# Sharing the one-hot construction for the degree count between the Vector engine and GpSimd

A Trainium2 kernel in raw Bass, reviewed for correctness before it was run.

## The reference

~~~python
import numpy as np
import jax
import jax.numpy as jnp
def _softmax(x, axis=-1):
    return jax.nn.softmax(x, axis=axis)
def _gelu(x):
    return jax.nn.gelu(x, approximate=True)
def _silu(x):
    return jax.nn.silu(x)
def _sigmoid(x):
    return jax.nn.sigmoid(x)
def _layernorm(x, axis=-1, eps=1e-05):
    m = jnp.mean(x, axis=axis, keepdims=True)
    v = jnp.var(x, axis=axis, keepdims=True)
    return (x - m) / jnp.sqrt(v + eps)
def _scatter_add(tgt, idx, src, axis=0):
    return tgt.at[idx].add(src)
def _segment_sum(src, seg, n):
    return jax.ops.segment_sum(src, seg, n)
kernel_name = 'mk_gnn_resnorm_d1_gnn_r8_fce729'
def setup_inputs(seed: int=0):
    np.random.seed(seed)
    _w = jnp.asarray
    def _rec_inputs():
        import jax
        import jax.numpy as jnp
        _gk = jax.random.key(seed)
        x = -8.776e-05 + 1 * jax.random.normal(jax.random.fold_in(_gk, 1), (6250, 512), jnp.float32)
        _s = jax.random.randint(jax.random.fold_in(_gk, 2), (50000,), 0, 6250, jnp.int32)
        _d = jax.random.randint(jax.random.fold_in(_gk, 3), (50000,), 0, 6250, jnp.int32)
        _loop = jnp.arange(6250, dtype=jnp.int32)
        src = jnp.concatenate([_s, _d, _loop])
        dst = jnp.concatenate([_d, _s, _loop])
        _o = jnp.argsort(dst, stable=True)
        src = src[_o]
        dst = dst[_o]
        return (x, src, dst)
    x, src, dst = _rec_inputs()
    def _L0_gnn_setup():
        import jax, jax.numpy as jnp
        import numpy as np
        N_NODES = 1250
        N_EDGES = 20000
        D_IN = 512
        D_HID = 512
        D_OUT = 512
        def _gcn_norm(edge_index, n_nodes):
            loop = jnp.arange(n_nodes, dtype=edge_index.dtype)
            src = jnp.concatenate([edge_index[0], loop])
            dst = jnp.concatenate([edge_index[1], loop])
            deg = jax.ops.segment_sum(jnp.ones_like(dst, dtype=jnp.float32), dst, num_segments=n_nodes)
            dinv = jnp.where(deg > 0, jax.lax.rsqrt(jnp.maximum(deg, 1.0)), 0.0)
            norm = dinv[src] * dinv[dst]
            return (src, dst, norm)
        def _gcn_conv(x, W, b, src, dst, norm, n_nodes):
            xw = x @ W
            msg = xw[src] * norm[:, None]
            out = jax.ops.segment_sum(msg, dst, num_segments=n_nodes)
            return out + b
        key = jax.random.key(seed)
        ks = jax.random.split(key, 8)
        x = jax.random.normal(ks[0], (N_NODES, D_IN), dtype=jnp.float32)
        edge_index = jax.random.randint(ks[1], (2, N_EDGES), 0, N_NODES, dtype=jnp.int64)
        def glorot(k, fan_in, fan_out):
            s = jnp.sqrt(6.0 / (fan_in + fan_out))
            return jax.random.uniform(k, (fan_in, fan_out), dtype=jnp.float32, minval=-s, maxval=s)
        W1 = glorot(ks[2], D_IN, D_HID)
        W2 = glorot(ks[3], D_HID, D_OUT)
        W3 = glorot(ks[4], D_OUT, D_OUT)
        b1 = jnp.zeros((D_HID,), jnp.float32)
        b2 = jnp.zeros((D_OUT,), jnp.float32)
        b3 = jnp.zeros((D_OUT,), jnp.float32)
        return {'x': x, 'edge_index': edge_index, 'W1': W1, 'b1': b1, 'W2': W2, 'b2': b2, 'W3': W3, 'b3': b3}
    _L0_gnn_all = _L0_gnn_setup()
    _L0_gnn_in = {k: v for k, v in _L0_gnn_all.items() if k in ('W1', 'b1', 'W2', 'b2', 'W3', 'b3')}
    del _L0_gnn_all
    return {'x': x, 'src': src, 'dst': dst, 'L0_gnn_W1': _L0_gnn_in['W1'], 'L0_gnn_b1': _L0_gnn_in['b1'], 'L0_gnn_W2': _L0_gnn_in['W2'], 'L0_gnn_b2': _L0_gnn_in['b2'], 'L0_gnn_W3': _L0_gnn_in['W3'], 'L0_gnn_b3': _L0_gnn_in['b3']}
def reference(x, src, dst, L0_gnn_W1, L0_gnn_b1, L0_gnn_W2, L0_gnn_b2, L0_gnn_W3, L0_gnn_b3):
    import jax
    import jax.numpy as jnp
    def _L0_gnn_ref(x, edge_index, W1, b1, W2, b2, W3, b3):
        import jax, jax.numpy as jnp
        import numpy as np
        N_NODES = 1250
        N_EDGES = 20000
        D_IN = 512
        D_HID = 512
        D_OUT = 512
        def _gcn_norm(edge_index, n_nodes):
            loop = jnp.arange(n_nodes, dtype=edge_index.dtype)
            src = jnp.concatenate([edge_index[0], loop])
            dst = jnp.concatenate([edge_index[1], loop])
            deg = jax.ops.segment_sum(jnp.ones_like(dst, dtype=jnp.float32), dst, num_segments=n_nodes)
            dinv = jnp.where(deg > 0, jax.lax.rsqrt(jnp.maximum(deg, 1.0)), 0.0)
            norm = dinv[src] * dinv[dst]
            return (src, dst, norm)
        def _gcn_conv(x, W, b, src, dst, norm, n_nodes):
            xw = x @ W
            msg = xw[src] * norm[:, None]
            out = jax.ops.segment_sum(msg, dst, num_segments=n_nodes)
            return out + b
        n = x.shape[0]
        src, dst, norm = _gcn_norm(edge_index, n)
        h = _gcn_conv(x, W1, b1, src, dst, norm, n)
        h = _gcn_conv(h, W2, b2, src, dst, norm, n)
        h = _gcn_conv(h, W3, b3, src, dst, norm, n)
        return h
    edge_index = jnp.stack([src, dst])
    x = _layernorm(x + _L0_gnn_ref(x, edge_index, L0_gnn_W1, L0_gnn_b1, L0_gnn_W2, L0_gnn_b2, L0_gnn_W3, L0_gnn_b3), axis=-1)
    return x
_drawn_inputs = setup_inputs
def setup_inputs(seed=0):
    import zlib
    import numpy as np
    out = dict(_drawn_inputs(seed))
    spreads = {'L0_gnn_b1': (0.0, 0.1), 'L0_gnn_b2': (0.0, 0.1), 'L0_gnn_b3': (0.0, 0.1)}
    factors = {}
    for name, (base, spread) in spreads.items():
        noise = np.random.default_rng([zlib.crc32(name.encode()), seed]).standard_normal(out[name].shape)
        drawn = base * np.exp(spread * noise) if base else spread * noise
        out[name] = jnp.asarray(drawn.astype(out[name].dtype))
    for name, factor in factors.items():
        out[name] = (out[name] * factor).astype(out[name].dtype)
    return out
~~~

## The kernel before

This version passed the check below.

Parts that the change does not touch are left out, as marked.

~~~python
from contextlib import ExitStack
import concourse.bass as bass
from concourse import mybir
F32 = mybir.dt.float32
I32 = mybir.dt.int32
BF16 = mybir.dt.bfloat16
ALU = mybir.AluOpType
ACT = mybir.ActivationFunctionType
AX = mybir.AxisListType
P = 128
EPS = 1e-5
LAYERS = 3
CPQ = 4
QUADS = 4
CPS = CPQ * QUADS
GPS = 2
SPARE = 8 * P
LOW = 16
COUNTS = 8
def gcn_three_layers_resnorm(nc, x, src, dst, W1, b1, W2, b2, W3, b3, out):
    N, D = x.shape
    E = src.shape[0]
    FB = D // P
    TILES = -(-N // P)
    LAST = N - (TILES - 1) * P
    STEPS = -(-E // (P * CPS))
    GROUPS = STEPS * GPS
    CHUNKS = STEPS * CPS
    ROW_BLOCKS = -(-CHUNKS // P)
    COLS = ROW_BLOCKS * P
    FULL_ROWS = E // P
    FULL_BLOCKS = FULL_ROWS // P
    TAIL_ROWS = FULL_ROWS - FULL_BLOCKS * P
    TAIL_EDGES = E - FULL_ROWS * P
    X_BATCH = 4
    X_BATCHES = (TILES - 1) // X_BATCH
    LN_STEPS = 6
    W_STEPS = 4 * FB + 4
    CPG = CPS // GPS
    GPB = GROUPS // COUNTS
    CPB = GPB * CPG
    MIDS = 2 * P // LOW
    PADS = CHUNKS - -(-E // P)
    def lag_of(i):
        return 1 - (SPARE * N + i * P * (E - CPS * N)) // -(E * P)
    LAGS = sorted({lag_of(i) for i in range(STEPS)})
    PARTS = [(lag, min(i for i in range(STEPS) if lag_of(i) == lag),
              1 + max(i for i in range(STEPS) if lag_of(i) == lag)) for lag in LAGS]
    LOOP_TILES = STEPS - LAGS[-1]
    CONSTS = 7 + len(PARTS)
    assert LAGS == list(range(LAGS[0], LAGS[-1] + 1)) and [lag_of(i) for i in range(STEPS)] == sorted(map(lag_of, range(STEPS)))
    assert all(b - a > 2 for lag, a, b in PARTS) and PARTS[0][2] > LAGS[0] + 1 and LOOP_TILES == TILES - 2
    assert D == 512 and STEPS % 2 == 0 and LAST < P and TAIL_EDGES and PADS <= CPQ - 3
    assert (TILES - 1) % X_BATCH == 0 and FULL_BLOCKS + 1 == ROW_BLOCKS
    assert GROUPS % COUNTS == 0 and COUNTS % 2 == 0 and GPB * MIDS <= 256
    y_dram = [nc.dram_tensor(f"y{l}_dram", [N, D], F32, kind="Internal").ap() for l in range(LAYERS)]
    with ExitStack() as ctx:
        def sb(name, shape, dt):
            return ctx.enter_context(nc.sbuf_tensor(name, shape, dt))
        def sem(name):
            return ctx.enter_context(nc.semaphore(name))
# ... lines 62 to 95 left out
        SPLIT = (0, 1, 1, 2)
        SPLIT_QUADS = sum(n > 0 for n in SPLIT)
# ... lines 98 to 127 left out
        lists = carve(CHUNKS)
        low_list, mid_list = (lists[:, l * CHUNKS // 2:(l + 1) * CHUNKS // 2].bitcast(BF16) for l in range(2))
        order_gap = lists
        place_i = lists.bitcast(I32)
# ... lines 132 to 134 left out
        group_first = carve(GROUPS)
        def hots(rows):
            return carve(2 * rows * CPB // 2).bitcast(BF16).rearrange("p (b n c) -> p b n c", b=2, n=rows)
        low_hot = hots(LOW)
        mid_hot = hots(MIDS)
        assert cut[0] <= CPS * D
        counts = tmp[0:LOW, 2 * COLS:2 * COLS + GROUPS * MIDS]
        assert GROUPS * MIDS <= 2 * COLS
        counts_turned = h_sb[0:GROUPS, 0:2 * P]
        tile_hot = h_sb[0:GROUPS, 2 * P:2 * P + 2 * TILES].rearrange("g (k t) -> g k t", k=2)
        tile_col = h_sb[0:GROUPS, 2 * P + 2 * TILES:2 * P + 2 * TILES + 3]
        assert 2 * P + 2 * TILES + 3 <= D and GROUPS <= P
        cut[0] = 0
        any_int = carve(CHUNKS).bitcast(I32)
        any_tile = carve(CHUNKS)
        any_lo_hot = places(CPS, P)
        any_hi_hot = places(CPS, TILES)
        assert cut[0] <= CPS * D
        small = onehot[:, :, :, :].rearrange("p q c n -> p (q c n)")
        b_row = small[:, 0:2 * D].rearrange("p (l d) -> p l d", l=2)
        b_cols = small[:, 2 * D:4 * D].rearrange("p (l d) -> p l d", l=2)
        dst_keep = wT[:, 2:4, :].rearrange("p k n -> p (k n)")[:, 0:CHUNKS]
        dst_off = w23[:, 3, 0:CPS]
        ps = ctx.enter_context(nc.psum_tensor("ps", [P, 8, 512], F32))
        ORDER_BANK, TURN_BANK, PRODUCT_BANK, DEG_BANK = 4, 4, 5, 7
        LAST_TURN_BANK, LAST_PRODUCT_BANK = 6, 2
        GROUP_BANK = 4
        turned = ps[:, :, :].rearrange("p b n -> p (b n)")
        consts_ready = sem("consts_ready")
        pads_ready = sem("pads_ready")
        tail_zeroed = sem("tail_zeroed")
        dst_loaded = sem("dst_loaded")
        src_loaded = sem("src_loaded")
        w_loaded = sem("w_loaded")
        x_all_loaded = sem("x_all_loaded")
        dve_done = sem("dve_done")
        rows_float = sem("rows_float")
        edges_turned = sem("edges_turned")
        dst_ready = sem("dst_ready")
        base_spread = sem("base_spread")
        places_ready = sem("places_ready")
        deg_counted = sem("deg_counted")
        counts_copied = sem("counts_copied")
        counts_back = sem("counts_back")
        counts_ready = sem("counts_ready")
        tile_hot_ready = sem("tile_hot_ready")
        deg_merged = sem("deg_merged")
        deg_ready = sem("deg_ready")
        sqrt_done = sem("sqrt_done")
        dinv_ready = sem("dinv_ready")
        w_step = sem("w_step")
        w_copied = sem("w_copied")
        y0_scaled = sem("y0_scaled")
        y0_stored = sem("y0_stored")
        groups_ready = sem("groups_ready")
        order_checked = sem("order_checked")
        order_summed = sem("order_summed")
        path_known = sem("path_known")
        idx_staged = sem("idx_staged")
        hot_ready = sem("hot_ready")
        gathered = [sem(f"gathered{r}") for r in range(QUADS)]
        last_gathered = [sem(f"last_gathered{k}") for k in range(CPQ)]
        split_high = sem("split_high")
        split_less = sem("split_less")
        split_mid = sem("split_mid")
        split_ready = sem("split_ready")
        summed = sem("summed")
        added = sem("added")
        tile_staged = sem("tile_staged")
        tile_turned = sem("tile_turned")
        turn_copied = sem("turn_copied")
        tile_multiplied = sem("tile_multiplied")
        h_ready = sem("h_ready")
        y_ready = sem("y_ready")
# ... lines 209 to 224 left out
        def run_layer(eng, step, tail):
            for lag, first, end in PARTS:
                if first == 0:
                    for i in range(lag):
                        step(i, None)
                    step(lag, 0)
                    start = lag + 1
                else:
                    step(first, None)
                    start = first + 1
                with eng.Fori(start, min(end, STEPS - 1)) as i:
                    step(i, i - lag)
            step(STEPS - 1, LOOP_TILES - 1)
            tail()
        def run_tiles(eng, work):
            work(0)
            with eng.Fori(1, TILES - 1) as t:
                work(t)
            work(TILES - 1)
# ... lines 244 to 262 left out
        def node_rows(dram, t):
            return dram[bass.ds(P * t, rows_of(t)), :]
        def tile_of(t):
            return acc[:, bass.ds(D * t, D)]
        @block.sync
        def _(sp):
# ... lines 269 to 288 left out
            sp.dma_start(acc[0:LAST, (TILES - 1) * D:TILES * D], x[whole:N, :]).then_inc(x_all_loaded, 16)
            with sp.Fori(0, X_BATCHES) as k:
                sp.wait_ge(y0_scaled, X_BATCH * k + X_BATCH)
                sp.dma_start(y_dram[0][bass.ds(X_BATCH * P * k, X_BATCH * P), :].rearrange("(t p) d -> p t d", p=P),
                             acc[:, bass.ds(X_BATCH * D * k, X_BATCH * D)].rearrange("p (t d) -> p t d", d=D)
                             ).then_inc(y0_stored, 16)
            sp.wait_ge(y0_scaled, TILES)
            sp.dma_start(node_rows(y_dram[0], TILES - 1), acc[0:LAST, (TILES - 1) * D:TILES * D]).then_inc(y0_stored, 16)
            def store(layer, t):
                sp.wait_ge(y_ready, layer * TILES + t + 1)
                sp.dma_start(node_rows(y_dram[layer + 1], t), acc[0:rows_of(t), bass.ds(D * t, D)]).then_inc(y_stored, 16)
            def load_and_finish(t):
                if not is_static(t, 0):
                    sp.wait_ge(ln_step, LN_STEPS * t + (1 - LN_STEPS))
                sp.dma_start(x_sb[0:rows_of(t), :], node_rows(x, t)).then_inc(x_loaded, 16)
                sp.wait_ge(o_ready, t + 1)
                sp.dma_start(node_rows(out, t), row_sb[0:rows_of(t), :]).then_inc(o_stored, 16)
            def tile_work(layer, t):
                if t is not None:
                    if layer < LAYERS - 1:
                        store(layer, t)
                    else:
                        load_and_finish(t)
            def last_tiles(layer):
                for k in range(2):
                    t = LOOP_TILES + k
                    if layer < LAYERS - 1:
                        store(layer, t)
                    else:
                        sp.wait_ge(o_ready, t + 1)
                        sp.dma_start(node_rows(out, t), last_row[k][0:rows_of(t), :]).then_inc(o_stored, 16)
            with order_holds(sp):
                for layer in range(LAYERS):
                    if layer == LAYERS - 1:
                        for k in range(2):
                            t = LOOP_TILES + k
                            sp.dma_start(last_x[k][0:rows_of(t), :], node_rows(x, t)).then_inc(last_x_loaded, 16)
                    run_layer(sp, lambda i, t: tile_work(layer, t), lambda: last_tiles(layer))
            with sp.Else():
                for layer in range(LAYERS):
                    run_tiles(sp, lambda t: tile_work(layer, t))
            sp.wait_ge(o_stored, 16 * TILES)
        @block.gpsimd
        def _(pool):
            pads = slice(FULL_BLOCKS * P, COLS)
            pool.memset(dst_rows[:, pads].bitcast(I32), N).then_inc(pads_ready, 1)
            pool.memset(src_rows[:, pads].bitcast(I32), 0).then_inc(pads_ready, 1)
            pool.memset(ident[:, :], 0.0).then_inc(consts_ready, 1)
            pool.memset(ones[:, :], 1.0).then_inc(consts_ready, 1)
            pool.wait_ge(consts_ready, 2)
            pool.affine_select(out=ident[:, :], in_=ident[:, :], compare_op=ALU.not_equal, fill=1.0, base=0,
                               pattern=[[-1, P]], channel_multiplier=1).then_inc(consts_ready, 1)
            rows = [(place_iota[:, :], 1, P, 0, 0), (tile_iota[:, :], 1, TILES, 0, 0), (own_place[:, :], 1, 1, 0, 1),
                    (tile_first[:, :], P, TILES, 0, 0)]
            rows += [(step_first[:, a:b], P, b - a, P * (a - lag + 1), 0) for lag, a, b in PARTS]
            for row, by, width, base, down in rows:
                pool.iota(row, [[by, width]], base=base, channel_multiplier=down,
                          allow_small_or_imprecise_dtypes=True).then_inc(consts_ready, 1)
            pool.memset(acc[:, (TILES - 1) * D:], 0.0).then_inc(tail_zeroed, 1)
            def rows_stored(layer):
                if layer == 0:
                    pool.wait_ge(y0_stored, 16 * (X_BATCHES + 1))
                else:
                    pool.wait_ge(y_stored, 16 * TILES * layer)
            def gather(layer, s, landed):
                pool.indirect_dma_start(ring[:, s, :], None, y_dram[layer],
                                        bass.IndirectOffsetOnAxis(ap=idx_stage[:, s:s + 1], axis=0),
                                        bounds_check=N - 1, oob_is_err=False).then_inc(landed, 16)
            def gather_step(layer, i):
                for r in range(QUADS):
                    quad = pool.to_reg(layer * STEPS * QUADS + QUADS * i + (r + 1))
                    rows_stored(layer)
                    pool.wait_ge(idx_staged, quad)
                    if is_static(i, STEPS - 1) and r == QUADS - 1:
                        for k in range(CPQ - PADS):
                            gather(layer, r * CPQ + k, last_gathered[k])
                    else:
                        for k in range(CPQ):
                            gather(layer, r * CPQ + k, gathered[r])
            def gather_any(layer, i):
                turn = pool.to_reg(layer * STEPS + 1 + i)
                rows_stored(layer)
                pool.wait_ge(any_staged, turn)
                for s in range(CPS):
                    gather(layer, s, any_gathered)
            with order_holds(pool):
                for layer in range(LAYERS):
                    run_layer(pool, lambda i, t: gather_step(layer, i), lambda: None)
            with pool.Else():
                for layer in range(LAYERS):
                    with pool.Fori(0, STEPS) as i:
                        gather_any(layer, i)
        @block.tensor
        def _(pe):
            def turn_list(rows, at):
                for b in range(ROW_BLOCKS):
                    mm = pe.transpose(turned[:, at + b * P:at + (b + 1) * P], rows[:, b * P:(b + 1) * P], ident[:, :])
                mm.then_inc(edges_turned, 1)
            pe.wait_ge(consts_ready, CONSTS)
            pe.wait_ge(rows_float, 1)
            turn_list(dst_rows, 0)
            pe.wait_ge(dst_ready, 1)
            firsts = dst_f[0:1, 0:CHUNKS:CPG]
            pe.matmul(ps[:, GROUP_BANK, 0:GROUPS], ones[0:1, :], firsts, start=True, stop=True)
            pe.matmul(ps[0:GROUPS, GROUP_BANK, GROUPS:GROUPS + 1], firsts, ones[0:1, 0:1],
                      start=True, stop=True).then_inc(base_spread, 1)
            def count_batch(j, buf):
                pe.wait_ge(places_ready, j + 1)
                for g in range(GPB):
                    for k in range(CPG):
                        mm = pe.matmul(turned[0:LOW, bass.ds(256 * j + g * MIDS, MIDS)], low_hot[:, buf, :, g * CPG + k],
                                       mid_hot[:, buf, :, g * CPG + k], start=(k == 0), stop=(k == CPG - 1),
                                       skip_group_check=True)
                mm.then_inc(deg_counted, 1)
            def merge_counts():
                pe.wait_ge(counts_copied, 1)
                for m in range(MIDS):
                    mm = pe.transpose(ps[0:GROUPS, GROUP_BANK, 256 + m * LOW:256 + (m + 1) * LOW],
                                      counts[:, m:GROUPS * MIDS:MIDS], ident[0:LOW, 0:LOW])
                mm.then_inc(counts_back, 1)
                pe.wait_ge(tile_hot_ready, 1)
                pe.wait_ge(counts_ready, 1)
                for part in range(2):
                    mm = pe.matmul(ps[:, DEG_BANK, 0:TILES], counts_turned[:, part * P:(part + 1) * P], tile_hot[:, part, :],
                                   start=(part == 0), stop=(part == 1))
                mm.then_inc(deg_merged, 1)
            def count_any(j, buf, first, last):
                pe.wait_ge(any_places, j + 1)
                for k in range(CPS):
                    mm = pe.matmul(ps[:, DEG_BANK, 0:TILES], any_lo_hot[:, buf, k, :], any_hi_hot[:, buf, k, :],
                                   start=(first and k == 0), stop=(last and k == CPS - 1), skip_group_check=True)
                mm.then_inc(any_counted, 1)
            at = [0]
            def weight_bank(needs):
                k = at[0]
                at[0] += 1
                if max(needs, k - 1) > 0:
                    pe.wait_ge(w_copied, max(needs, k - 1))
                return ps[:, 5 + k % 2, :]
            def turn_weight(w, j):
                bank = weight_bank(0)
                for i in range(FB):
# ... lines 431 to 437 left out
            def spread_bias(l):
                bank = weight_bank(0)
                for k in range(FB):
                    mm = pe.matmul(bank[:, k * P:(k + 1) * P], b_row[0:1, l, k * P:(k + 1) * P], ones[0:1, :],
                                   start=True, stop=True)
                mm.then_inc(w_step, 1)
            def weight_step(k):
# ... lines 445 to 459 left out
            for k in range(FB):
                weight_step(k)
            with pe.Fori(0, COUNTS // 2) as m:
                for buf in range(2):
                    count_batch(2 * m + buf, buf)
            merge_counts()
            pe.wait_ge(order_checked, 1)
            pe.matmul(ps[0:1, ORDER_BANK, 0:1], broken[:, 0:1], ones[:, 0:1], start=True, stop=True).then_inc(order_summed, 1)
            pe.wait_ge(rows_float, 2)
            turn_list(src_rows, 1024)
            for k in range(FB, W_STEPS):
                weight_step(k)
            def sum_quad(layer, i, r):
# ... lines 473 to 476 left out
                opens, closes = r % GPS == 0, r % GPS == GPS - 1
                if opens and not (layer == 0 and is_static(i, 0)):
                    pe.wait_ge(added, 2 * GPS * i + 2 * (layer * GROUPS + bank + 1 - GPS))
                chunks = CPQ - PADS if last else CPQ
                splits = SPLIT[r] if layer == 0 else 0
                for k in range(splits, chunks):
                    if last and k > 0:
                        pe.wait_ge(last_gathered[k], 16 * (layer + 1))
                    mm = pe.matmul(ps[:, bank, :], onehot[:, r, k, :], ring[:, r * CPQ + k, :],
                                   start=(opens and k == splits), stop=(closes and k == chunks - 1 and not splits),
                                   skip_group_check=True)
                if splits:
                    pe.wait_ge(split_ready, SPLIT_QUADS * i + r)
                    for k in range(splits):
                        for n, rows in enumerate(split_parts[r]):
                            mm = pe.matmul(ps[:, bank, :], split_hot[:, hot_at[r] + k, :], rows[:, k, :], start=False,
                                           stop=(closes and k == splits - 1 and n == 2), skip_group_check=True)
                mm.then_inc(summed, 1)
            def turn_tile(t):
                pe.wait_ge(tile_staged, t + 1)
                if not is_static(t, 0):
                    pe.wait_ge(turn_copied, t)
                for k in range(FB):
                    mm = pe.transpose(ps[:, TURN_BANK, k * P:(k + 1) * P], row_sb[:, k * P:(k + 1) * P], ident[:, :])
                mm.then_inc(tile_turned, 1)
            def multiply_tile(t):
                pe.wait_ge(turn_copied, t + 1)
                if not is_static(t, 0):
                    pe.wait_ge(h_ready, t)
                for k in range(FB):
# ... lines 507 to 509 left out
            def step(layer, i, t):
                sum_quad(layer, i, 0)
                sum_quad(layer, i, 1)
                if layer == 0 and t is not None:
                    turn_tile(t)
                sum_quad(layer, i, 2)
                if layer == 0 and t is not None:
                    multiply_tile(t)
                sum_quad(layer, i, 3)
            def last_tiles(layer):
# ... lines 520 to 522 left out
                for j in range(2):
                    rows = tile_of(LOOP_TILES + j)
                    for k in range(FB):
                        mm = pe.transpose(ps[:, LAST_TURN_BANK + j, k * P:(k + 1) * P], rows[:, k * P:(k + 1) * P], ident[:, :])
                    mm.then_inc(tile_turned, 1)
                for j in range(2):
# ... lines 529 to 543 left out
            with order_holds(pe):
                for layer in range(LAYERS):
                    run_layer(pe, lambda i, t: step(layer, i, t), lambda: last_tiles(layer))
            with pe.Else():
                count_any(0, 0, True, False)
                count_any(1, 1, False, False)
                with pe.Fori(1, STEPS // 2 - 1) as m:
                    for buf in range(2):
                        count_any(2 * m + buf, buf, False, False)
                count_any(STEPS - 2, 0, False, False)
                count_any(STEPS - 1, 1, False, True)
                for layer in range(LAYERS):
                    with pe.Fori(0, STEPS) as i:
                        with pe.Fori(0, TILES) as t:
                            sum_any(layer, i, t)
                    if layer == 0:
                        run_tiles(pe, any_tile_product)
        @block.scalar
        def _(act):
# ... lines 563 to 571 left out
            copy_weights(0, FB)
            act.wait_ge(deg_counted, COUNTS)
            act.copy(counts.rearrange("p (b n) -> p b n", b=COUNTS),
                     turned[0:LOW, 0:256 * COUNTS].rearrange("p (b n) -> p b n", b=COUNTS)[:, :, 0:GPB * MIDS]
                     ).then_inc(counts_copied, 1)
            act.wait_ge(counts_back, 1)
# ... lines 578 to 581 left out
            def stage_rows(t):
                if not is_static(t, 0):
                    act.wait_ge(tile_turned, t)
                act.activation(row_sb[:, :], tile_of(t), ACT.Copy).then_inc(tile_staged, 1)
            def keep_turned(t):
                act.wait_ge(tile_turned, t + 1)
                if not is_static(t, 0):
                    act.wait_ge(tile_multiplied, t)
                act.activation(turned_sb, ps[:, TURN_BANK, :], ACT.Copy).then_inc(turn_copied, 1)
            def scale_rows(layer, t, h=h_sb):
                act.wait_ge(h_ready, layer * TILES + t + 1)
                act.activation(tile_of(t), h[:, :], ACT.Copy, scale=dinv[:, bass.ds(t, 1)]).then_inc(y_ready, 1)
            def std(t):
                act.wait_ge(ln_step, LN_STEPS * t + 5)
# ... lines 596 to 615 left out
            def first_layer_step(i, t):
                split_quad(i, 1)
                if t is not None:
                    act.wait_ge(added, fast_done(0, i))
                    stage_rows(t)
                split_quad(i, 2)
                if t is not None:
                    keep_turned(t)
                split_quad(i, 3)
                if t is not None:
                    scale_rows(0, t)
            def fast_step(layer, i, t):
# ... lines 628 to 631 left out
            def last_tiles(layer):
# ... lines 633 to 636 left out
                for k in range(2):
                    if layer < LAYERS - 1:
                        scale_rows(layer, LOOP_TILES + k, last_h[k])
                    else:
                        std(LOOP_TILES + k)
            with order_holds(act):
                root()
                copy_weights(FB, W_STEPS)
                act.wait_ge(dinv_ready, 1)
                for layer in range(LAYERS):
                    run_layer(act, lambda i, t: fast_step(layer, i, t), lambda: last_tiles(layer))
            with act.Else():
                copy_weights(FB, W_STEPS)
                root()
                act.wait_ge(dinv_ready, 1)
                for layer in range(LAYERS):
                    run_tiles(act, lambda t: work(layer, t, any_added, any_done(layer)))
        @block.vector
        def _(dve):
            count = [0]
            def link(ins):
                count[0] += 1
                ins.then_inc(dve_done, 1)
                dve.wait_ge(dve_done, count[0])
            dve.wait_ge(dst_loaded, 16 * 3)
            dve.tensor_copy(dst_rows, dst_rows.bitcast(I32)).then_inc(rows_float, 1)
            used = dst_f[:, 0:CHUNKS]
            rel = dst_rel[:, 0:CHUNKS]
            part = part_i[:, 0:CHUNKS]
            dve.wait_ge(base_spread, 1)
            tile_int = tile_col[:, 0:1].bitcast(I32)
            dve.tensor_copy(tile_int, ps[0:GROUPS, GROUP_BANK, GROUPS:GROUPS + 1])
            link(dve.tensor_copy(group_base, ps[:, GROUP_BANK, 0:GROUPS]))
            link(dve.tensor_copy(group_int, group_base))
            link(dve.tensor_scalar(group_place.bitcast(I32), group_int, 7, None, ALU.arith_shift_right))
            link(dve.tensor_scalar(group_first, group_place.bitcast(I32), float(P), None, ALU.mult))
            link(dve.tensor_tensor(rel.rearrange("p (g c) -> p g c", c=CPG), used.rearrange("p (g c) -> p g c", c=CPG),
                                   group_first.unsqueeze(2).broadcast_to([P, GROUPS, CPG]), ALU.subtract))
            link(dve.tensor_scalar(part, rel, LOW - 1, None, ALU.bitwise_and))
            dve.tensor_copy(low_list, part)
            link(dve.tensor_scalar(rel, rel, LOW.bit_length() - 1, None, ALU.arith_shift_right))
            link(dve.tensor_copy(mid_list, rel))
            def place_batch(j, buf, first):
                if not first:
                    dve.wait_ge(deg_counted, j - 1)
                for hot, values, rows in ((low_hot, low_list, LOW), (mid_hot, mid_list, MIDS)):
                    for n in range(rows):
                        one = dve.tensor_scalar(hot[:, buf, n, :], values[:, bass.ds(CPB * j, CPB)], float(n), None, ALU.is_equal)
                one.then_inc(places_ready, 1)
            place_batch(0, 0, True)
            place_batch(1, 1, True)
            with dve.Fori(1, COUNTS // 2) as m:
                for buf in range(2):
                    place_batch(2 * m + buf, buf, False)
            dve.wait_ge(consts_ready, CONSTS)
            link(dve.tensor_scalar(tile_int, tile_int, 7, None, ALU.arith_shift_right))
            link(dve.tensor_copy(tile_col[:, 1:2], tile_int))
            link(dve.tensor_scalar(tile_col[:, 2:3], tile_col[:, 1:2], 1.0, None, ALU.add))
            dve.tensor_scalar(tile_hot[:, 0, :], tile_iota[0:GROUPS, :], tile_col[:, 1:2], None, ALU.is_equal)
            dve.tensor_scalar(tile_hot[:, 1, :], tile_iota[0:GROUPS, :], tile_col[:, 2:3], None,
                              ALU.is_equal).then_inc(tile_hot_ready, 1)
            def gap_to(firsts, n):
                return dve.tensor_tensor(order_gap.rearrange("p (g c) -> p g c", g=n), used.rearrange("p (g c) -> p g c", g=n),
                                         firsts.unsqueeze(2).broadcast_to([P, n, CHUNKS // n]), ALU.subtract)
            link(gap_to(group_base, GROUPS))
            link(dve.tensor_reduce(broken[:, 0:1], order_gap, AX.X, ALU.max))
            link(dve.tensor_reduce(broken[:, 1:2], order_gap, AX.X, ALU.min))
            link(gap_to(step_first[:, :], STEPS))
            link(dve.tensor_reduce(broken[:, 2:3], order_gap, AX.X, ALU.min))
            link(dve.tensor_tensor(broken[:, 3:4], broken[:, 1:2], broken[:, 2:3], ALU.min))
            link(dve.tensor_scalar(broken[:, 3:4], broken[:, 3:4], 0.0, None, ALU.is_lt))
            link(dve.tensor_scalar(broken[:, 0:1], broken[:, 0:1], float(P - 1), None, ALU.is_gt))
            dve.tensor_tensor(broken[:, 0:1], broken[:, 0:1], broken[:, 3:4], ALU.add).then_inc(order_checked, 1)
            dve.wait_ge(src_loaded, 16 * 3)
            dve.tensor_copy(src_rows, src_rows.bitcast(I32)).then_inc(rows_float, 1)
            dve.wait_ge(order_summed, 1)
            dve.tensor_copy(unordered[:, :], ps[0:1, ORDER_BANK, 0:1]).then_inc(path_known, 1)
            def keep_edges():
                link(dve.tensor_copy(place_i, used))
# ... lines 716 to 735 left out
            def scale_x():
                dve.wait_ge(dinv_ready, 1)
                dve.wait_ge(x_all_loaded, 32)
                def scale(t):
                    dve.tensor_scalar(tile_of(t), tile_of(t), dinv[:, bass.ds(t, 1)], None, ALU.mult).then_inc(y0_scaled, 1)
                with dve.Fori(0, X_BATCHES) as k:
                    for r in range(X_BATCH):
                        scale(X_BATCH * k + r)
                scale(TILES - 1)
            def place_any(j, buf, first):
                if not first:
                    dve.wait_ge(any_counted, j - 1)
                for hot, iota, values, width in ((any_lo_hot, place_iota, lo_f, P), (any_hi_hot, tile_iota, any_tile, TILES)):
                    one = dve.tensor_tensor(hot[:, buf, :, :], iota[:, :].unsqueeze(1).broadcast_to([P, CPS, width]),
                                            values[:, bass.ds(CPS * j, CPS)].unsqueeze(2).broadcast_to([P, CPS, width]),
                                            ALU.is_equal)
                one.then_inc(any_places, 1)
            def stage_indices(quad, r):
                dve.tensor_copy(idx_stage[:, r * CPQ:(r + 1) * CPQ],
                                src_idx[:, bass.ds(CPQ * quad, CPQ)]).then_inc(idx_staged, 1)
            def stage_places(layer, quad, r):
                splits = SPLIT[r] if layer == 0 else 0
                for k in range(splits):
                    dve.tensor_scalar(split_hot[:, hot_at[r] + k, :], place_iota[:, :], lo_f[:, bass.ds(CPQ * quad + k, 1)],
                                      None, ALU.is_equal)
                chunks = CPQ - splits
                dve.tensor_tensor(onehot[:, r, splits:CPQ, :], place_iota[:, :].unsqueeze(1).broadcast_to([P, chunks, P]),
                                  lo_f[:, bass.ds(CPQ * quad + splits, chunks)].unsqueeze(2).broadcast_to([P, chunks, P]),
                                  ALU.is_equal).then_inc(hot_ready, 1)
            def stage_quad(layer, quad, r):
                stage_indices(quad, r)
# ... lines 767 to 777 left out
            def finish_quad(layer, i, r):
                dve.wait_ge(summed, layer * STEPS * QUADS + QUADS * i + (r + 1))
                closes = r % (QUADS // GPS) == QUADS // GPS - 1
                if not is_static(i, STEPS - 1):
                    stage_quad(layer, QUADS * i + (QUADS + r), r)
                if closes:
# ... lines 784 to 786 left out
            def add_group(layer, i, bank):
                g = GPS * i + bank
                if not (layer == 0 and is_static(g, 0)):
                    dve.wait_ge(added, 2 * g + 2 * layer * GROUPS)
                t = dve.value_load(group_tile[0:1, bass.ds(g, 1)], min_val=0, max_val=TILES - 1)
                for part in range(2):
                    rows = tile_of(t + part)
                    dve.scalar_tensor_tensor(out=rows, in0=ps[:, bank, :], scalar=mask[:, part, bass.ds(g, 1)],
                                             in1=rows, op0=ALU.mult, op1=ALU.add).then_inc(added, 1)
            def bias_rows(layer, t, h=h_sb, bank=PRODUCT_BANK):
                if layer == 0:
                    dve.wait_ge(tile_multiplied, t + 1)
                if h is h_sb and not (layer == 0 and is_static(t, 0)):
                    dve.wait_ge(y_ready, layer * TILES + t)
                dve.scalar_tensor_tensor(out=h[:, :], in0=ps[:, bank, :] if layer == 0 else tile_of(t),
                                         scalar=dinv[:, bass.ds(t, 1)], in1=bias[:, layer, :],
                                         op0=ALU.mult, op1=ALU.add).then_inc(h_ready, 1)
            def norm_rows(t, last=None):
                row = h_sb[:, :]
                done = LN_STEPS * t
                if not is_static(t, 0):
                    dve.wait_ge(o_ready, t)
                if last is None:
# ... lines 810 to 830 left out
                dve.tensor_scalar(row_sb[:, :] if last is None else last_row[last][:, :], row, ln[:, 6:7], ln[:, 10:11], ALU.subtract, ALU.mult).then_inc(o_ready, 1)
            def rows(layer, t):
                if layer < LAYERS - 1:
                    bias_rows(layer, t)
# ... lines 835 to 867 left out
            def stage_any(i):
                dve.tensor_copy(idx_stage[:, :], src_idx[:, bass.ds(CPS * i, CPS)]).then_inc(any_staged, 1)
            def add_any(layer, i, t):
                n = TILES * i + t
# ... lines 872 to 875 left out
                dve.tensor_tensor(onehot[:, :, :, :].rearrange("p q c n -> p (q c) n"),
                                  place_iota[:, :].unsqueeze(1).broadcast_to([P, CPS, P]),
                                  dst_off.unsqueeze(2).broadcast_to([P, CPS, P]), ALU.is_equal).then_inc(any_hot, 1)
                dve.wait_ge(any_summed, n + (before + 1))
                dve.wait_ge(any_added, n + (before + 1))
# ... lines 881 to 921 left out
_INS = ["x", "src", "dst", "L0_gnn_W1", "L0_gnn_b1", "L0_gnn_W2", "L0_gnn_b2", "L0_gnn_W3", "L0_gnn_b3"]
def kernel(**inputs):
# ... lines 924 to 928 left out
    for name in _INS:
        a = np.ascontiguousarray(inputs[name])
        arrays[f"in_{name}_dram"] = a
        aps.append(nc.dram_tensor(f"in_{name}_dram", a.shape, mybir.dt.from_np(a.dtype), kind="ExternalInput").ap())
    out = nc.dram_tensor("out_0_dram", inputs["x"].shape, F32, kind="ExternalOutput").ap()
# ... lines 934 to 937 left out
~~~

## The change

The degree count compares each edge's low and mid digit with constants to build bf16 one-hot rows, and the tensor engine multiplies these rows. All 32 comparisons of a batch used to run on the Vector engine. The change gives the last `POOL_MIDS = 6` mid rows of each batch to GpSimd, which is otherwise idle at that point, to shorten the Vector engine's part. `lists_ready` tells GpSimd that the digit lists exist, and `pool_places_ready` tells the tensor engine that GpSimd's rows of a batch are written.

~~~diff
--- before.py
+++ after.py
@@ -15,8 +15,9 @@
 CPS = CPQ * QUADS
 GPS = 2
 SPARE = 8 * P
 LOW = 16
+POOL_MIDS = 6
 COUNTS = 8
 def gcn_three_layers_resnorm(nc, x, src, dst, W1, b1, W2, b2, W3, b3, out):
     N, D = x.shape
     E = src.shape[0]
@@ -171,8 +172,10 @@
         rows_float = sem("rows_float")
         edges_turned = sem("edges_turned")
         dst_ready = sem("dst_ready")
         base_spread = sem("base_spread")
+        lists_ready = sem("lists_ready")
+        pool_places_ready = sem("pool_places_ready")
         places_ready = sem("places_ready")
         deg_counted = sem("deg_counted")
         counts_copied = sem("counts_copied")
         counts_back = sem("counts_back")
@@ -344,8 +347,20 @@
             for row, by, width, base, down in rows:
                 pool.iota(row, [[by, width]], base=base, channel_multiplier=down,
                           allow_small_or_imprecise_dtypes=True).then_inc(consts_ready, 1)
             pool.memset(acc[:, (TILES - 1) * D:], 0.0).then_inc(tail_zeroed, 1)
+            def pool_place_batch(j, buf, first):
+                if not first:
+                    pool.wait_ge(deg_counted, j - 1)
+                for n in range(MIDS - POOL_MIDS, MIDS):
+                    one = pool.tensor_scalar(mid_hot[:, buf, n, :], mid_list[:, bass.ds(CPB * j, CPB)], float(n), None, ALU.is_equal)
+                one.then_inc(pool_places_ready, 1)
+            pool.wait_ge(lists_ready, 1)
+            pool_place_batch(0, 0, True)
+            pool_place_batch(1, 1, True)
+            with pool.Fori(1, COUNTS // 2) as m:
+                for buf in range(2):
+                    pool_place_batch(2 * m + buf, buf, False)
             def rows_stored(layer):
                 if layer == 0:
                     pool.wait_ge(y0_stored, 16 * (X_BATCHES + 1))
                 else:
@@ -393,8 +408,9 @@
             pe.matmul(ps[0:GROUPS, GROUP_BANK, GROUPS:GROUPS + 1], firsts, ones[0:1, 0:1],
                       start=True, stop=True).then_inc(base_spread, 1)
             def count_batch(j, buf):
                 pe.wait_ge(places_ready, j + 1)
+                pe.wait_ge(pool_places_ready, j + 1)
                 for g in range(GPB):
                     for k in range(CPG):
                         mm = pe.matmul(turned[0:LOW, bass.ds(256 * j + g * MIDS, MIDS)], low_hot[:, buf, :, g * CPG + k],
                                        mid_hot[:, buf, :, g * CPG + k], start=(k == 0), stop=(k == CPG - 1),
@@ -674,13 +690,14 @@
                                    group_first.unsqueeze(2).broadcast_to([P, GROUPS, CPG]), ALU.subtract))
             link(dve.tensor_scalar(part, rel, LOW - 1, None, ALU.bitwise_and))
             dve.tensor_copy(low_list, part)
             link(dve.tensor_scalar(rel, rel, LOW.bit_length() - 1, None, ALU.arith_shift_right))
-            link(dve.tensor_copy(mid_list, rel))
+            dve.tensor_copy(mid_list, rel).then_inc(lists_ready, 1)
+            dve.wait_ge(lists_ready, 1)
             def place_batch(j, buf, first):
                 if not first:
                     dve.wait_ge(deg_counted, j - 1)
-                for hot, values, rows in ((low_hot, low_list, LOW), (mid_hot, mid_list, MIDS)):
+                for hot, values, rows in ((low_hot, low_list, LOW), (mid_hot, mid_list, MIDS - POOL_MIDS)):
                     for n in range(rows):
                         one = dve.tensor_scalar(hot[:, buf, n, :], values[:, bass.ds(CPB * j, CPB)], float(n), None, ALU.is_equal)
                 one.then_inc(places_ready, 1)
             place_batch(0, 0, True)
~~~

## The check

The check is the build for the chip, then a run in the instruction-level simulator with its race detector on. The run must end, and the outputs must be finite and agree with the reference within bounds. The ways it can end:

A. it passes
B. a data race: two accesses to the same memory (SBUF, PSUM or DRAM) that nothing orders, a PSUM bank conflict among them
C. a semaphore race: a wait that different increments can meet, or an increment or clear that is not ordered with a wait and can change what the wait sees
D. deadlock or hang: instructions wait on each other for ever, whether the build finds the cycle, the simulator stops, or the run times out
E. NaN or inf turns up in an output or on the way
F. wrong values: finite, but they differ from the reference by more than the check allows
G. a read of memory that was never written or still holds another tile's data, or an access out of bounds
H. the build refuses the kernel: no space, an operand or instruction that the hardware rules do not allow, or a check of the builder such as low-precision accumulation
I. the chip stops the program with an error

## The review, before the run

Sizes: E = 106250, STEPS = 52, GROUPS = 104, CHUNKS = 832, CPG = 8, GPB = 13, CPB = 104, MIDS = 16, COUNTS = 8.

**Row split.** The Vector engine writes `low_hot` rows 0..15 and `mid_hot` rows 0..9. GpSimd writes `range(MIDS - POOL_MIDS, MIDS)`, rows 10..15. Every row is written once and no bytes are shared.

**Start of GpSimd's work.** `dve.tensor_copy(mid_list, rel).then_inc(lists_ready, 1)` precedes `pool.wait_ge(lists_ready, 1)`, so GpSimd reads a finished list. The Vector engine waits on the same increment. Taking this copy out of `link` removes one increment and one count together, so later `dve_done` targets still match. `low_list` is covered by the following `link`, and GpSimd does not read it.

**Hot buffers.** `pool_places_ready` gets 2 + 3·2 = 8 increments. The tensor engine waits for j + 1, at most 8. GpSimd reuses a buffer after `pool.wait_ge(deg_counted, j - 1)`, which means batch j − 2 has been multiplied. The increment sits on the last of six in-order instructions, the idiom used on the Vector engine. Later ring gathers into this storage come after `y0_stored`, hence after all counting.

**Deadlock.** GpSimd issues every `consts_ready` increment and `tail_zeroed` before it waits on `lists_ready`. `base_spread` needs only those constants and the loaded edges. Batches 0 and 1 need no `deg_counted`. There is no cycle.

**Legality.** GpSimd touches only SBUF operands, with a bf16 stream and an immediate compare. The dynamic slice and loop mirror the Vector engine's. Numerics are unchanged, since the digits are at most 15 and exact in bf16.

**End of life of `mid_list`.** This place deserves the least trust. `low_list` and `mid_list` are bf16 views of `lists`, and `order_gap = lists` is the same storage. After its last batch the Vector engine runs `link(gap_to(group_base, GROUPS))`, which writes all 832 words of `order_gap`.

Before the change every reader of the lists was on the Vector engine, and its own waits on `dve_done` before `gap_to` protected this reuse. GpSimd is now a second reader, so the reuse needs a wait covering GpSimd's last read.

The Vector engine's latest wait with news of GpSimd's batches is in `place_batch(7)`: `dve.wait_ge(deg_counted, j - 1)`, i.e. 6. That means batches 0..5 were multiplied, and through `pool_places_ready` that GpSimd finished batches 0..5. It says nothing of batches 6 and 7.

Between there and `gap_to` come `dve.wait_ge(consts_ready, CONSTS)`, five small instructions and waits on `dve_done`. The `consts_ready` increments all precede GpSimd's comparisons in its program. The Vector engine does not wait on `pool_places_ready`, on `deg_counted` 8 or on `counts_ready` there. `order_summed`, which would imply all eight batches, is waited on only after both `gap_to` calls.

GpSimd's batch 6 reads `mid_list` elements 624..727, words 728..779 of `lists`. Batch 7 reads elements 728..831, words 780..831. Both ranges lie inside the `gap_to` write, and no semaphore path orders the read before the write.

GpSimd has 6 comparisons per batch against 26 on the Vector engine, so it will probably finish first and the values may come out right. That is timing, not ordering. The Trainium skill's overview page says engines run in parallel and synchronize only through semaphores, so the race detector should report this pair. If GpSimd did lag, it would compare halves of fp32 gaps as digits and corrupt the degrees.

A Vector-engine wait for `pool_places_ready` 8 before `gap_to`, or separate storage for `order_gap`, would close it.

Later reuses (`place_i`, `any_int`, the ring) come after `order_summed` or later and are safe.

Chances: A 9%, B 83%, C 1%, D 2%, E 0.5%, F 1%, G 0.5%, H 3%, I 0%.

Forecast: B

## The result

The version failed with a data race.

~~~text
RaceCondition: Single-core race (core 0)
WRITE(ring) without proper synchronization with prior op READ(ring) which is Pool instruction #61, but this WRITE is only synchronized with Pool instructions through #55.
Prior Instruction I-571 :  PL TensorScalarPtr out=[dt.bfloat16@ring_set+14552:[[16384, 128], [1, 104]]] in=[dt.bfloat16@ring_set:R[Pool_tmp_565][[16384, 128], [1, 104]], 15] op0=AluOpType.is_equal reverse0=False op1=AluOpType.bypass reverse1=False apply_transpose=False is_tensor_scalar_addr=False is_scalar_tensor_tensor=False is_tensor_tensor_scan=False negate_second_output=False  update:S[pool_places_ready]++1
Current Instruction I-6154 : DVE TensorTensor out=[dt.float32@ring_set+3584:[[8192, 128], [1, 832]]] in=[dt.float32@ring_set+896:[[8192, 128], [1, 832]], dt.float32@ring_set+4416:[[8192, 128], [1, 104], [0, 8]]] op=AluOpType.subtract  update:S[dve_done]++1
~~~

## The repair

A later version passed the same check. Against the failing version:

~~~diff
--- before.py
+++ after.py
@@ -342,30 +342,25 @@
             pool.affine_select(out=ident[:, :], in_=ident[:, :], compare_op=ALU.not_equal, fill=1.0, base=0,
                                pattern=[[-1, P]], channel_multiplier=1).then_inc(consts_ready, 1)
             rows = [(place_iota[:, :], 1, P, 0, 0), (tile_iota[:, :], 1, TILES, 0, 0), (own_place[:, :], 1, 1, 0, 1),
                     (tile_first[:, :], P, TILES, 0, 0)]
             rows += [(step_first[:, a:b], P, b - a, P * (a - lag + 1), 0) for lag, a, b in PARTS]
             for row, by, width, base, down in rows:
                 pool.iota(row, [[by, width]], base=base, channel_multiplier=down,
                           allow_small_or_imprecise_dtypes=True).then_inc(consts_ready, 1)
             pool.memset(acc[:, (TILES - 1) * D:], 0.0).then_inc(tail_zeroed, 1)
-            def pool_place_batch(j, buf, first):
-                if not first:
+            pool.wait_ge(lists_ready, 1)
+            for j in range(COUNTS):
+                if j >= 2:
                     pool.wait_ge(deg_counted, j - 1)
                 for n in range(MIDS - POOL_MIDS, MIDS):
-                    one = pool.tensor_scalar(mid_hot[:, buf, n, :], mid_list[:, bass.ds(CPB * j, CPB)], float(n), None, ALU.is_equal)
+                    one = pool.tensor_scalar(mid_hot[:, j % 2, n, :], mid_list[:, j * CPB:(j + 1) * CPB], float(n), None, ALU.is_equal)
                 one.then_inc(pool_places_ready, 1)
-            pool.wait_ge(lists_ready, 1)
-            pool_place_batch(0, 0, True)
-            pool_place_batch(1, 1, True)
-            with pool.Fori(1, COUNTS // 2) as m:
-                for buf in range(2):
-                    pool_place_batch(2 * m + buf, buf, False)
             def rows_stored(layer):
                 if layer == 0:
                     pool.wait_ge(y0_stored, 16 * (X_BATCHES + 1))
                 else:
                     pool.wait_ge(y_stored, 16 * TILES * layer)
             def gather(layer, s, landed):
                 pool.indirect_dma_start(ring[:, s, :], None, y_dram[layer],
                                         bass.IndirectOffsetOnAxis(ap=idx_stage[:, s:s + 1], axis=0),
                                         bounds_check=N - 1, oob_is_err=False).then_inc(landed, 16)
@@ -709,18 +704,19 @@
             link(dve.tensor_scalar(tile_int, tile_int, 7, None, ALU.arith_shift_right))
             link(dve.tensor_copy(tile_col[:, 1:2], tile_int))
             link(dve.tensor_scalar(tile_col[:, 2:3], tile_col[:, 1:2], 1.0, None, ALU.add))
             dve.tensor_scalar(tile_hot[:, 0, :], tile_iota[0:GROUPS, :], tile_col[:, 1:2], None, ALU.is_equal)
             dve.tensor_scalar(tile_hot[:, 1, :], tile_iota[0:GROUPS, :], tile_col[:, 2:3], None,
                               ALU.is_equal).then_inc(tile_hot_ready, 1)
             def gap_to(firsts, n):
                 return dve.tensor_tensor(order_gap.rearrange("p (g c) -> p g c", g=n), used.rearrange("p (g c) -> p g c", g=n),
                                          firsts.unsqueeze(2).broadcast_to([P, n, CHUNKS // n]), ALU.subtract)
+            dve.wait_ge(pool_places_ready, COUNTS)
             link(gap_to(group_base, GROUPS))
             link(dve.tensor_reduce(broken[:, 0:1], order_gap, AX.X, ALU.max))
             link(dve.tensor_reduce(broken[:, 1:2], order_gap, AX.X, ALU.min))
             link(gap_to(step_first[:, :], STEPS))
             link(dve.tensor_reduce(broken[:, 2:3], order_gap, AX.X, ALU.min))
             link(dve.tensor_tensor(broken[:, 3:4], broken[:, 1:2], broken[:, 2:3], ALU.min))
             link(dve.tensor_scalar(broken[:, 3:4], broken[:, 3:4], 0.0, None, ALU.is_lt))
             link(dve.tensor_scalar(broken[:, 0:1], broken[:, 0:1], float(P - 1), None, ALU.is_gt))
             dve.tensor_tensor(broken[:, 0:1], broken[:, 0:1], broken[:, 3:4], ALU.add).then_inc(order_checked, 1)
~~~

## Which parts matter

Each of these was run through the same check:

- only the part of the repair at lines 351 to 362 (from `def pool_place_batch(j, buf, first):`) of the failing version: failed with a data race, as before
- only the part of the repair at lines 718 to 718 (from `link(gap_to(group_base, GROUPS))`) of the failing version: passed the check

## Why

**The fault.** The change makes GpSimd a second reader of `mid_list`. Its comparisons read `mid_list[:, bass.ds(CPB * j, CPB)]`. `mid_list` is a bf16 view of the second half of `lists`, and `order_gap = lists` is the same storage. The Vector engine overwrites all of it in `link(gap_to(group_base, GROUPS))`. Before the change only the Vector engine read the lists. After it, nothing makes the Vector engine wait for GpSimd's last reads.

**What the Vector engine knew.** Its last wait with news of GpSimd's batches is `dve.wait_ge(deg_counted, j - 1)` with j = 7, so it waits for 6. Batches 0 to 5 have then been multiplied. The tensor engine had waited `pool_places_ready` ≥ j + 1 for each, so GpSimd had finished them. Nothing before `gap_to` covers batches 6 and 7. `consts_ready` is raised only by GpSimd instructions that come earlier in its program, and `order_summed` is waited for only after both `gap_to` calls.

**The message.**
- The write goes to `ring_set+3584`, 832 fp32 words, with a 104-value operand repeated 8 times. This is the first `gap_to`, since GROUPS = 104 and CPG = 8.
- The read is the comparison with 15 that raises `pool_places_ready`, the last of a batch. Its input address is in a register, so it belongs to the `Fori` and not to the static batches 0 and 1.
- The output offset is 14552. If the carves left out before `group_first` take three times 104 words, `mid_hot` starts at bf16 element 12992, and 12992 + 15 · 104 = 14552. That is row 15 of buffer 0, hence batch 2, 4 or 6. Batches 2 and 4 are ordered, so this is batch 6.
- #61 lies six after #55, which is one batch of `POOL_MIDS = 6` comparisons. That fits "through batch 5".

Batch 6 reads elements 624 to 727 of `mid_list`. These are words 728 to 779 of `lists`, or `ring_set` words 4312 to 4363, inside the write's 3584 to 4415. By the code batch 7 is unordered as well; the message names only one pair.

**The repair.** The line that removes the fault is `dve.wait_ge(pool_places_ready, COUNTS)` before the first `gap_to`. Run alone, it passed.

It is a cure, not a way to quiet the check. `pool_places_ready` is raised once per batch, on the batch's last comparison, eight times in all, so 8 means every batch is done. The Trainium skill's "GPSIMD Engine Reference" says that an instruction completes when all eight cores have finished, and that a core takes the next instruction after its share of the one before. Completion of the last comparison therefore covers the earlier ones. The same wait also protects the second `gap_to` and later uses of `lists` by the Vector engine.

The other part replaces GpSimd's `Fori` by a Python loop with static slices. It issues the same comparisons, waits and increments. Run alone, it failed with a data race as before, so it has nothing to do with the cure.

**Not settled.** How the checker numbers Pool instructions from the start is not shown; only the gap of six is used. No run shows whether GpSimd really lags behind the write. Separate storage for `order_gap` would remove the shared bytes too, but that is not run.

## On a chip

It could do harm: the code has no wait here that covers GpSimd's batches 6 and 7, and the Trainium skill's "The Big Picture" page says that engines run in parallel and synchronize only through semaphores. If GpSimd were still in batch 6 or 7 when `gap_to` wrote, it could compare halves of fp32 gaps as digits, and the degrees could come out wrong. How likely that timing is on a chip, nothing shown tells.

## The review in hindsight

The review forecast B and named the pair that the tool reported. The deciding step was to follow `mid_list` past its last use to the next writer of its bytes, `order_gap = lists`. It then asked what the Vector engine's last wait proves: "`dve.wait_ge(deg_counted, j - 1)`, i.e. 6. That means batches 0..5 were multiplied". The tool's "only synchronized with Pool instructions through #55" against #61 is this one-batch gap.

It also checked the waits that might have closed the gap, `consts_ready` and `order_summed`, and placed each in program order. The remedy it proposed, a Vector-engine wait for `pool_places_ready` 8 before `gap_to`, is the line that passed alone.

One remark is weaker than the rest. "GpSimd has 6 comparisons per batch against 26 on the Vector engine, so it will probably finish first" counts instructions on two different engines without their durations. The forecast did not depend on it, and the review itself added "That is timing, not ordering."

## What to carry to other kernels

When work moves to a second engine, check its inputs as well as its outputs: every buffer that it now reads gains a reader, and whoever next writes those bytes, under any alias, must wait for it. A wait like this one, which guards two alternating buffers before batch j, proves no more than that the batches up to j − 2 are finished, so something else must order the last two batches before the source is reused. Here one wait for the full count on the new engine's semaphore was enough to pass the check, while unrolling the loop alone left the race.
